# Start-up path reworked: one leading SBUF tensor with merged input DMAs, reordered seeding work on ScalarE and VectorE, and a shorter PSUM opening sequence

A Trainium2 kernel in raw Bass, reviewed for correctness before it was run.

## The reference

~~~python
import numpy as np
import jax
import jax.numpy as jnp
def _softmax(x, axis=-1):
    return jax.nn.softmax(x, axis=axis)
def _gelu(x):
    return jax.nn.gelu(x, approximate=True)
def _silu(x):
    return jax.nn.silu(x)
def _sigmoid(x):
    return jax.nn.sigmoid(x)
def _layernorm(x, axis=-1, eps=1e-05):
    m = jnp.mean(x, axis=axis, keepdims=True)
    v = jnp.var(x, axis=axis, keepdims=True)
    return (x - m) / jnp.sqrt(v + eps)
def _scatter_add(tgt, idx, src, axis=0):
    return tgt.at[idx].add(src)
def _segment_sum(src, seg, n):
    return jax.ops.segment_sum(src, seg, n)
kernel_name = 'mk_cond_resid_d2_seqx_r4_b4075b'
def setup_inputs(seed: int=0):
    np.random.seed(seed)
    _w = jnp.asarray
    def _rec_inputs():
        import jax
        import jax.numpy as jnp
        _rk = jax.random.key(seed)
        x = -0.000125 + 0.9999 * jax.random.normal(jax.random.fold_in(_rk, 1), (64, 64, 256), jnp.float32)
        _lenS = 64 - jax.random.randint(jax.random.fold_in(_rk, 7), (64,), 0, max(1, 64 // 4) + 1, jnp.int32)
        _lenS2 = 64 - jax.random.randint(jax.random.fold_in(_rk, 8), (64,), 0, max(1, 64 // 4) + 1, jnp.int32)
        cond_1024 = -0.00493535 + 1.00056 * jax.random.normal(jax.random.fold_in(_rk, 11), (64, 256), jnp.float32)
        return (x, cond_1024)
    x, cond_1024 = _rec_inputs()
    def _L0_cond_setup():
        import jax, jax.numpy as jnp
        from jax import lax
        import numpy as np
        B, T, U = (64, 128, 256)
        key = jax.random.key(seed)
        k1, k2, k3 = jax.random.split(key, 3)
        x = jax.random.normal(k1, (B, T, U), dtype=jnp.float32)
        h0 = jax.random.normal(k2, (B, U), dtype=jnp.float32)
        limit = float(np.sqrt(6.0 / (2 * U + 2 * U)))
        weight = jax.random.uniform(k3, (2 * U, 2 * U), minval=-limit, maxval=limit, dtype=jnp.float32)
        bias = jnp.zeros((2 * U,), dtype=jnp.float32)
        return {'x': x, 'h0': h0, 'weight': weight, 'bias': bias}
    _L0_cond_all = _L0_cond_setup()
    _L0_cond_in = {k: v for k, v in _L0_cond_all.items() if k in ('weight', 'bias')}
    del _L0_cond_all
    def _L1_cond_setup():
        import jax, jax.numpy as jnp
        import numpy as np
        NUM_EXPERTS = 4
        TOP_K = 2
        key = jax.random.key(seed)
        ks = jax.random.split(key, 16)
        B, L, D, E, H = (8, 192, 256, NUM_EXPERTS, 1024)
        s = 0.02
        return {'context_c': jax.random.normal(ks[0], (B, L, D), jnp.float32), 'time_cond': jax.random.normal(ks[1], (B, D), jnp.float32), 'gate_w': jax.random.normal(ks[2], (3 * D, E), jnp.float32) * s, 'gate_b': jnp.zeros((E,), jnp.float32), 'time_w': jax.random.normal(ks[3], (D, 2 * E), jnp.float32) * s, 'time_b': jnp.zeros((2 * E,), jnp.float32), 'ew1': jax.random.normal(ks[4], (E, D, H), jnp.float32) * s, 'eb1': jnp.zeros((E, H), jnp.float32), 'ew2': jax.random.normal(ks[5], (E, H, D), jnp.float32) * s, 'eb2': jnp.zeros((E, D), jnp.float32), 'sw1': jax.random.normal(ks[6], (D, H), jnp.float32) * s, 'sb1': jnp.zeros((H,), jnp.float32), 'sw2': jax.random.normal(ks[7], (H, D), jnp.float32) * s, 'sb2': jnp.zeros((D,), jnp.float32)}
    _L1_cond_all = _L1_cond_setup()
    _L1_cond_in = {k: v for k, v in _L1_cond_all.items() if k in ('gate_w', 'gate_b', 'time_w', 'time_b', 'ew1', 'eb1', 'ew2', 'eb2', 'sw1', 'sb1', 'sw2', 'sb2')}
    del _L1_cond_all
    return {'x': x, 'cond_1024': cond_1024, 'L0_cond_weight': _L0_cond_in['weight'], 'L0_cond_bias': _L0_cond_in['bias'], 'L1_cond_gate_w': _L1_cond_in['gate_w'], 'L1_cond_gate_b': _L1_cond_in['gate_b'], 'L1_cond_time_w': _L1_cond_in['time_w'], 'L1_cond_time_b': _L1_cond_in['time_b'], 'L1_cond_ew1': _L1_cond_in['ew1'], 'L1_cond_eb1': _L1_cond_in['eb1'], 'L1_cond_ew2': _L1_cond_in['ew2'], 'L1_cond_eb2': _L1_cond_in['eb2'], 'L1_cond_sw1': _L1_cond_in['sw1'], 'L1_cond_sb1': _L1_cond_in['sb1'], 'L1_cond_sw2': _L1_cond_in['sw2'], 'L1_cond_sb2': _L1_cond_in['sb2']}
def reference(x, cond_1024, L0_cond_weight, L0_cond_bias, L1_cond_gate_w, L1_cond_gate_b, L1_cond_time_w, L1_cond_time_b, L1_cond_ew1, L1_cond_eb1, L1_cond_ew2, L1_cond_eb2, L1_cond_sw1, L1_cond_sb1, L1_cond_sw2, L1_cond_sb2):
    import jax
    import jax.numpy as jnp
    def _L0_cond_ref(x, h0, weight, bias):
        import jax, jax.numpy as jnp
        from jax import lax
        import numpy as np
        B, T, U = (64, 128, 256)
        units = h0.shape[-1]
        def step(h, xt):
            cell_inputs = jnp.concatenate([xt, h], axis=-1)
            m = cell_inputs @ weight + bias
            g_act = m[:, :units]
            c_act = m[:, units:]
            c = jnp.tanh(c_act)
            g = jax.nn.sigmoid(g_act + 1.0)
            h_new = g * h + (1.0 - g) * c
            return (h_new, h_new)
        xs = jnp.swapaxes(x, 0, 1)
        _, ys = lax.scan(step, h0, xs)
        return jnp.swapaxes(ys, 0, 1)
    def _L1_cond_ref(context_c, time_cond, gate_w, gate_b, time_w, time_b, ew1, eb1, ew2, eb2, sw1, sb1, sw2, sb2):
        import jax, jax.numpy as jnp
        import numpy as np
        NUM_EXPERTS = 4
        TOP_K = 2
        B, L, D = context_c.shape
        E, K = (NUM_EXPERTS, TOP_K)
        L_head = L_wrist = L // 3
        head = context_c[:, :L_head]
        wrist = context_c[:, L_head:L_head + L_wrist]
        proprio = context_c[:, L_head + L_wrist:]
        full_agg = context_c.mean(axis=1)
        hp_agg = jnp.concatenate([head, proprio], axis=1).mean(axis=1)
        wp_agg = jnp.concatenate([wrist, proprio], axis=1).mean(axis=1)
        gate_in = jnp.concatenate([full_agg, hp_agg, wp_agg], axis=-1)
        gate_logits = gate_in @ gate_w + gate_b
        mod = jax.nn.silu(time_cond) @ time_w + time_b
        scale, shift = jnp.split(mod, 2, axis=-1)
        gate_logits = gate_logits * (1.0 + scale) + shift
        gate_scores = jax.nn.softmax(gate_logits, axis=-1)
        topk_w, topk_i = jax.lax.top_k(gate_scores, K)
        topk_w = topk_w / (topk_w.sum(axis=-1, keepdims=True) + 1e-08)
        onehot = (topk_i[..., None] == jnp.arange(E)[None, None, :]).astype(context_c.dtype)
        w_be = jnp.sum(topk_w[..., None] * onehot, axis=1)
        mask = np.ones((E, L), dtype=np.float32)
        mask[1, L_head:L_head + L_wrist] = 0.0
        mask[2, :L_head] = 0.0
        mask = jnp.asarray(mask)
        out = jnp.zeros_like(context_c)
        for e in range(E):
            h = jax.nn.gelu(context_c @ ew1[e] + eb1[e], approximate=True)
            y = h @ ew2[e] + eb2[e]
            out = out + w_be[:, e][:, None, None] * mask[e][None, :, None] * y
        shared = jax.nn.gelu(context_c @ sw1 + sb1, approximate=True) @ sw2 + sb2
        return out + shared
    x = x + _L0_cond_ref(x, cond_1024, L0_cond_weight, L0_cond_bias)
    x = x + _L1_cond_ref(x, cond_1024, L1_cond_gate_w, L1_cond_gate_b, L1_cond_time_w, L1_cond_time_b, L1_cond_ew1, L1_cond_eb1, L1_cond_ew2, L1_cond_eb2, L1_cond_sw1, L1_cond_sb1, L1_cond_sw2, L1_cond_sb2)
    return x
_drawn_inputs = setup_inputs
def setup_inputs(seed=0):
    import zlib
    import numpy as np
    out = dict(_drawn_inputs(seed))
    spreads = {'L0_cond_bias': (0.0, 0.1),
     'L1_cond_gate_b': (0.0, 0.1),
     'L1_cond_time_b': (0.0, 0.1),
     'L1_cond_eb1': (0.0, 0.378),
     'L1_cond_eb2': (0.0, 0.1),
     'L1_cond_sb1': (0.0, 0.1),
     'L1_cond_sb2': (0.0, 0.1)}
    factors = {}
    for name, (base, spread) in spreads.items():
        noise = np.random.default_rng([zlib.crc32(name.encode()), seed]).standard_normal(out[name].shape)
        drawn = base * np.exp(spread * noise) if base else spread * noise
        out[name] = jnp.asarray(drawn.astype(out[name].dtype))
    for name, factor in factors.items():
        out[name] = (out[name] * factor).astype(out[name].dtype)
    return out
~~~

## The kernel before

This version passed the check below.

Parts that the change does not touch are left out, as marked.

~~~python
from contextlib import ExitStack
import concourse.bass as bass
from concourse import mybir
F32 = mybir.dt.float32
F32R = mybir.dt.float32r
BF16 = mybir.dt.bfloat16
I32 = mybir.dt.int32
ALU = mybir.AluOpType
ACT = mybir.ActivationFunctionType
AX_X = mybir.AxisListType.X
P = 128
B = 64
T = 64
D = 256
K = D // P
E = 4
HID = 1024
NCH = HID // P
GT = 8
NG = T // GT
NS = NG + 1
QT = 4
SLOTS = 8
WIDE = 12
LAST = 10
HEAD = T // 3
PROP = T - 2 * HEAD
EARLY = [0, 5, 10]
IN_RANGE = "a slot holds the number of the one batch that took it, or 0 or 1"
PHASES = [(0, 0, LAST), (1, 0, 6), (1, 6, LAST)]
LOW_LAG = 3
MAXG = (2 * B + (SLOTS - 1) * E + 3) // SLOTS
NSLOT = MAXG * WIDE
PIECE = 512
KEEP = 448
WCOLS = K * HID
RING = 3
ORDER = [E, 0, 3, 1, 2]
PROP_AT = 2 * HEAD
RUNS = [[(0, T)], [(0, HEAD), (PROP_AT, PROP)], [(HEAD, T - HEAD)], [(0, T)]]
TOKS = [sum(length for _, length in runs) for runs in RUNS]
MASKED_EXPERT = 1
assert PROP == HEAD + 1
RUN_OF = [0, 0, 3, 1, 2]
WEIGHTS_OF = [1, 1, 2, 3, 4]
LOADS = [2, None, 3, 4, None]
NQ = len(RUN_OF)
END = NQ - 1
SHORT = 5
SPLIT, SPLIT_E = 3, 2
assert RUN_OF[SPLIT] == ORDER[SPLIT_E + 1] == MASKED_EXPERT
PER = [SLOTS, SHORT, SLOTS, WIDE, LAST]
PAIR = 2 * WIDE - 1
COLS = [TOKS[e] * p - (TOKS[e] - PROP if q == SPLIT else 0) for q, (e, p) in enumerate(zip(RUN_OF, PER))]
USED = COLS[SPLIT]
COLS[SPLIT] = USED + USED % 2
MANY = 4096
LESS = SLOTS - SHORT
FEWEST = 3
NC, NJ = 7, 8
def over(values, n):
    return [v for v in values if v < B] + [MANY] * (n - sum(v < B for v in values))
GROUP_AT = [over([SLOTS * j - LESS * a for j in range(FEWEST + a // 3, B)], NC) for a in (1, 2, 3)]
# ... lines 64 to 66 left out
NCNT = len(GROUP_AT)
FIRST_RUN = [[-1, 1, 1, 0, 0, 0, FEWEST + 1 - LESS], [1, 0, 0, 0, 0, 0, FEWEST], [1, 0, 0, 1, 0, 0, FEWEST + 1],
             [1, 0, 0, 1, 1, 0, FEWEST + 2], [1, 0, 0, 1, 1, 1, FEWEST + 3]]
START_OF = [[0] * (NCNT + 1), *FIRST_RUN[1:4], FIRST_RUN[0], FIRST_RUN[4]]
COL_OF = [0, 4, 1, 2, 3, 5]
JUMP_AT = [[SLOTS * j for j in range(1, NJ + 1)], over([SLOTS * j for j in range(1, B)], NJ),
           over([PAIR * j for j in range(1, B)], NJ), over([LAST * j for j in range(1, B)], NJ)]
JUMP = [WIDE - SLOTS, WIDE - SLOTS, 1, WIDE - LAST]
CUT_AT = [j * PAIR + WIDE - 1 for j in range(3)]
assert CUT_AT[-1] + PAIR >= B and COLS[SPLIT] <= 512
POS_AT, LIST_AT = 2, 5
C_FIRST = [2, 3, 0, 1]
FIRST_PIECES = [0, 2, 4, 1, 3, 5, 6, 7]
PIECE_AT = {3: [0], 4: [1], 5: [2, 3], 6: [4], 7: [5], GT: [6], GT + 1: [7]}
PUT_OFF = [[], [], [], [0, 1], [2, 3], [4, 5], [6, 7], [8, 9], [10, 11], [12, 13], [14, 15], [16, 17],
           [18, 20], [19, 21], [22], [23]]
X_PARTS = [[0, 1], [2], [3], []]
X_HIGH_AT = {1: [GT, GT + 1], 2: [GT + 2, GT + 3]}
DVE_LOW = {6: 2, 7: 5, 8: SLOTS}
BOUNDS_AT = {9: (1, 2), 10: (3, 4), 11: (5,)}
C_TRI = 0
C_IOTA = C_TRI + B
C_BIDX = C_IOTA + NSLOT
C_EIGHTS = C_BIDX + 1
C_TIE = C_EIGHTS + NCNT * NC
C_CUM = C_TIE + E * E
C_JUMP = C_CUM + (NQ + 1) * (NCNT + 1)
C_BY = C_JUMP + E * NJ
C_CUT = C_BY + E
C_MASK = C_CUT + len(CUT_AT)
C_END = C_MASK + 2
S_B1, S_B2, S_GW, S_TW, S_GB, S_TB, S_B0 = 0, 40, 50, 74, 90, 94, 102
S_END = 106
def cond_resid_kernel(nc, x, w0, w_exp, small, consts, out):
    ctx = ExitStack()
    with ctx:
        def sb(name, shape, dt=F32):
            return ctx.enter_context(nc.sbuf_tensor(name, shape, dt))
        def psum(name, shape):
            return ctx.enter_context(nc.psum_tensor(name, shape, F32))
        def sem(name):
            return ctx.enter_context(nc.semaphore(name))
        acc = sb("acc", [P, K, T, B])
        x_hl = sb("x_hl", [P, 2, K, T, B], F32R)
        w_buf = [sb(f"w_buf{i}", [P, 2, 2 * WCOLS], F32R) for i in range(2)]
        shared_buf = sb("shared_buf", [P, 4096], F32R)
        xg = shared_buf[:].rearrange("p (i s k n) -> p i s k n", i=2, s=2, k=K)
        wx = shared_buf[:, 0:2048].rearrange("p (s k n) -> p s k n", s=2, k=K)
        y_all = sb("y_all", [P, 1536])
        wh = y_all[:].bitcast(BF16).rearrange("p (i k n) -> p i k n", i=3, k=K)
        y_w = y_all[:, 0:1024].rearrange("p (k n) -> p k n", k=K)
        agg = y_all[:, 640:640 + 3 * K * B].rearrange("p (i k b) -> p i k b", i=3, k=K)
        pick = y_all[0:B, 0:NSLOT]
        pick_w = y_all[0:B, NSLOT:2 * NSLOT]
        raw_w0 = acc[:, 0, 32:64, :].rearrange("p t b -> p (t b)").rearrange("p (k n) -> p k n", n=2 * D)
        stage = sb("stage", [P, RING, PIECE])
        g_f = sb("g_f", [P, 2, 512])
        g_hi = sb("g_hi", [P, 2, 512], F32R)
        g_lo = sb("g_lo", [P, 2, 512], F32R)
        uc = sb("uc", [P, 2, K, B])
        d_t = sb("d_t", [P, K, B])
        first = sb("first", [P, S_END + 2 * K * B])
        par = first[:, 0:S_END]
        h_f = first[:, S_END:S_END + 2 * K * B].rearrange("p (i k b) -> p i k b", i=2, k=K)
        h_r = sb("h_r", [P, K, B])
        h_b = sb("h_b", [P, 3, K, B], BF16)
        seg = sb("seg", [P, 3, K, B])
        con = sb("con", [P, C_END])
        turn = sb("turn", [P, 2])
        gs = sb("gs", [P, 96])
        w_col, w_bias = gs[:, 0:LAST], gs[:, LAST:2 * LAST]
        bias_z = gs[:, 82:82 + 2 * K]
        silu = con[:, 0:K * B]
        rest = g_f
# ... lines 141 to 143 left out
        cum = h_r[:, 1, 0:(NQ + 1) * (NCNT + 1)].rearrange("p (q e) -> p q e", q=NQ + 1)
        slot_w = uc[:].rearrange("p i k b -> p (i k b)")[:, 0:NSLOT]
        slot_b = h_f[0:1].rearrange("p i k b -> p (i k b)")[:, 0:WIDE + NSLOT].bitcast(I32)
        starts = gs[:, 30:30 + NQ + 1].bitcast(I32)
        zy = psum("zy", [P, 3 * K, 512])
        zb = zy[:, 0:4].rearrange("p (i a) (m t b) -> p i a m t b", i=2, m=2, t=QT)
        hp = [psum(f"hp{i}", [P, 512]) for i in range(2)]
        yp = [zy[:, 4 + k] for k in range(K)]
        gp, lists = zy[:, 0], zy[:, 1]
        y_rest = zy[:, 0]
        y_last = [zy[:, 2 + k] for k in range(K)]
        mod_f = gs[0:B, 0:8]
        logit = gs[0:B, 8:12]
# ... lines 157 to 166 left out
        cnt = gs[:, 65:65 + NCNT]
        ngr = gs[:, 72:72 + NCNT + 1]
        start_f = gs[:, 51:51 + NQ + 1]
        full = start_f[:, COL_OF[1]:COL_OF[1] + 1]
        more = gs[0:B, 22:22 + NJ]
        past = gs[0:B, 57:58]
        gslot = gs[0:B, 60:64]
        before = gs[0:B, 86:86 + E]
        cut = gs[0:B, 90:91]
        gslot2 = gs[0:B, 91:92]
        cut3 = gs[0:B, 92:92 + len(CUT_AT)]
        cmp_w = slot_w[0:B, :]
        s_first, s_wx, s_wh, s_con = (sem(n) for n in ("s_first", "s_wx", "s_wh", "s_con"))
        s_x0, s_x4, s_x1, s_x2, s_out = (sem(n) for n in ("s_x0", "s_x4", "s_x1", "s_x2", "s_out"))
        piece_in = [sem(f"piece_in{i}") for i in range(RING)]
        wx_hi, wx_split, bias_ready, warm_ready = (
            sem(n) for n in ("wx_hi", "wx_split", "bias_ready", "warm_ready"))
        opened, seeded_first, seeded_next, seeded = (sem(n) for n in ("opened", "seeded_first", "seeded_next", "seeded"))
        wh_first, wh_rest, wh_mid, wh_split = (
            sem(n) for n in ("wh_first", "wh_rest", "wh_mid", "wh_split"))
        x4_hi, x4_done = sem("x4_hi"), sem("x4_done")
        piece_hi, piece_done = sem("piece_hi"), sem("piece_done")
        raw_read, xs_hi, xa_hi, xs_done = (sem(n) for n in ("raw_read", "xs_hi", "xa_hi", "xs_done"))
        c_done, tanh_c = sem("c_done"), sem("tanh_c")
        z_done, tanh_done, d_done, q_done, h_done = (sem(n) for n in ("z_done", "tanh_done", "d_done", "q_done", "h_done"))
        h1_done, hr_done, h2_done, h3_done = (sem(n) for n in ("h1_done", "hr_done", "h2_done", "h3_done"))
        x1_sum, x1_hi, x1a_hi, x1_done, seg_done = (sem(n) for n in ("x1_sum", "x1_hi", "x1a_hi", "x1_done", "seg_done"))
        l1_done, l2_done, part_done, y_read = sem("l1_done"), sem("l2_done"), sem("part_done"), sem("y_read")
        gelu_done, ghi_done, glo_done = sem("gelu_done"), sem("ghi_done"), sem("glo_done")
        silu_t, silu_done, mod_mm = sem("silu_t"), sem("silu_done"), sem("mod_mm")
        agg_done, gate_mm, nmax_done, exp_done = sem("agg_done"), sem("gate_mm"), sem("nmax_done"), sem("exp_done")
        sel_done, pos_mm, starts_done, pick_done, list_mm, batches_done = (
            sem(n) for n in ("sel_done", "pos_mm", "starts_done", "pick_done", "list_mm", "batches_done"))
        pick_w_done, weight_mm = sem("pick_w_done"), sem("weight_mm")
        dve_math = sem("dve_math")
        gather_done, yw_done, add_done = sem("gather_done"), sem("yw_done"), sem("add_done")
        head_ready, out_ready = sem("head_ready"), sem("out_ready")
        col_done, w_ready, yw_last = sem("col_done"), sem("w_ready"), sem("yw_last")
        NP = 2 * WCOLS // PIECE
        def w_of(i):
# ... lines 207 to 220 left out
        def y_bank(r):
            return [zy[:, bass.ds(((r + 1) % 2) * K + 2 + k, 1), :].rearrange("p i n -> p (i n)") for k in range(K)]
        def steps_of(q):
            if isinstance(q, int) and q in (0, NS - 1):
# ... lines 225 to 241 left out
        def tokens_of(t, run, b):
            first, length = run
            return flat(t[..., first:first + length, bass.ds(b, 1)])
        def half_of(t, par, b):
            return flat(t[..., bass.ds(par * PROP_AT, PROP), bass.ds(b, 1)])
        def runs_of(e):
            at = [sum(length for _, length in RUNS[e][:i]) for i in range(len(RUNS[e]))]
            return [(run, slice(a, a + run[1])) for run, a in zip(RUNS[e], at)]
        def slot_cols(q, s):
            n = TOKS[RUN_OF[q]]
            return slice(s * n, USED if q == SPLIT and s == WIDE - 1 else (s + 1) * n)
        block = ctx.enter_context(nc.Block())
        @block.sync
        def _(sp):
            sp.dma_start(raw_w0[:, K:2 * K], w0[:, K * 2 * D:2 * K * 2 * D].rearrange("p (k n) -> p k n", k=K)).then_inc(s_wh, 16)
            sp.dma_start(acc[:, :, 0:QT], x[:, :, 0:QT]).then_inc(s_x0, 16)
            sp.dma_start(acc[:, :, QT:GT], x[:, :, QT:GT]).then_inc(s_x4, 16)
            sp.dma_start(acc[:, :, GT:T // 2], x[:, :, GT:T // 2]).then_inc(s_x1, 16)
            for n in range(len(ORDER) * NP):
                if n == RING:
                    sp.wait_ge(wx_split, K)
                    sp.wait_ge(wh_split, K)
                    sp.wait_ge(raw_read, 1)
                    sp.dma_start(acc[:, :, T // 2:T], x[:, :, T // 2:T]).then_inc(s_x2, 16)
                    sp.dma_start(con[:], consts).then_inc(s_con, 16)
                if n >= RING:
                    sp.wait_ge(piece_done, n - RING + 1)
                sp.dma_start(stage[:, n % RING], w_exp[ORDER[n // NP], :, piece_at(n)]).then_inc(piece_in[n % RING], 16)
            sp.wait_ge(head_ready, 1)
            sp.dma_start(out[:, :, 0:HEAD], acc[:, :, 0:HEAD]).then_inc(s_out, 16)
            for k in range(K):
                sp.wait_ge(out_ready, k + 1)
                sp.dma_start(out[:, k, HEAD:T], acc[:, k, HEAD:T]).then_inc(s_out, 16)
            sp.wait_ge(s_out, 16 * (1 + K))
        @block.gpsimd
        def _(pool):
            def x_low(s):
                pool.tensor_tensor(x_hl[:, 1, :, bass.ds(s, 1), :], acc[:, :, bass.ds(s, 1), :],
                                   x_hl[:, 0, :, bass.ds(s, 1), :].bitcast(F32), ALU.subtract).then_inc(xs_done, 1)
            def split_x(s, own):
                pool.tensor_copy(x_hl[:, 0, :, bass.ds(s, 1), :], acc[:, :, bass.ds(s, 1), :]).then_inc(xs_hi, 1)
                pool.wait_ge(xs_hi, own)
                x_low(s)
            def add_h(s, i, late=False):
                a = acc[:, :, bass.ds(s, 1), :].rearrange("p k t b -> p k (t b)")
                hi = x_hl[:, 0, :, bass.ds(s, 1), :].rearrange("p k t b -> p k (t b)")
                lo = x_hl[:, 1, :, bass.ds(s, 1), :].rearrange("p k t b -> p k (t b)")
                pool.wait_ge(h3_done if late else h_done, s + 2)
                pool.tensor_tensor(hi, a, h_f[:, 1 - i % 2], ALU.add).then_inc(x1_hi, 1)
                pool.tensor_tensor(a, a, h_f[:, 1 - i % 2], ALU.add).then_inc(x1_sum, 1)
                pool.wait_ge(x1_sum, s + 1)
                pool.tensor_tensor(lo, a, hi.bitcast(F32), ALU.subtract).then_inc(x1_done, 1)
            def head_sum(s):
                a = acc[:, :, s, :]
                pool.wait_ge(h3_done, s + 2)
                pool.tensor_tensor(a, a, h_f[:, 1 - s % 2], ALU.add).then_inc(x1_sum, 1)
            def head_low(s):
                pool.wait_ge(x1a_hi, s + 1)
                pool.tensor_tensor(x_hl[:, 1, :, s, :], acc[:, :, s, :], x_hl[:, 0, :, s, :].bitcast(F32),
                                   ALU.subtract).then_inc(x1_done, 1)
            def add_seg(s, nth):
# ... lines 303 to 380 left out
        def first_z(a):
            return hp[a][:, 0:2 * K * B].rearrange("p (k t b) -> p k t b", k=K, t=2)
        def z_of(s, i, buf, a):
            if isinstance(s, int) and s < 2:
# ... lines 385 to 387 left out
        def _(act):
            def seed(buf, done):
                act.activation(zy[:, 2 * buf:2 * buf + 2].rearrange("p a (m n) -> p (a m) n", m=K),
                               bias_z.unsqueeze(2).to_broadcast([P, 2 * K, QT * B]), ACT.Copy).then_inc(done, 1)
            def seed_next(a):
                act.activation(zb[:, 0, a, :, 2:QT].rearrange("p m t b -> p m (t b)"),
                               bias_z[:, a * K:(a + 1) * K].unsqueeze(2).to_broadcast([P, K, (QT - 2) * B]), ACT.Copy).then_inc(seeded_next, 1)
            def seed_half(buf, a, done):
                act.activation(zy[:, 2 * buf + a].rearrange("p (m n) -> p m n", m=K),
                               bias_z[:, a * K:(a + 1) * K].unsqueeze(2).to_broadcast([P, K, QT * B]), ACT.Copy).then_inc(done, 1)
            def tanh(s, i, buf):
                act.wait_ge(c_done, s + 1)
                act.activation(uc[:, 1], z_of(s, i, buf, 1), ACT.Tanh).then_inc(tanh_c, 1)
                act.wait_ge(z_done, s + 1)
                act.activation(uc[:, 0], z_of(s, i, buf, 0), ACT.Tanh, scale=0.5).then_inc(tanh_done, 1)
                if i % QT == QT - 1:
                    act.wait_ge(tanh_c, s + 1)
                    act.wait_ge(tanh_done, s + 1)
                    seed(buf, seeded)
            def gelu_chunk(g, j, e, n, very_first=False, keep=False):
                c = g * NCH + j
                act.wait_ge(l1_done, c + 1)
                if not very_first:
                    act.wait_ge(glo_done, c - 3 if keep and j >= 2 else c - 1)
                act.activation(raw_of(j, n, keep), hp[j % 2][:, 0:n], ACT.Gelu_apprx_tanh,
                               bias=par[:, S_B1 + e * NCH + j:S_B1 + e * NCH + j + 1]).then_inc(gelu_done, 1)
                act.wait_ge(gelu_done, c + 1)
                if keep:
                    act.wait_ge(l2_done, c - NCH + 1)
                elif not very_first:
                    act.wait_ge(l2_done, c - 1)
                act.activation(chunk_of(j, n, keep)[0], raw_of(j, n, keep), ACT.Copy).then_inc(ghi_done, 1)
            def x_high(t):
                act.activation(x_hl[:, 0, :, t, :], acc[:, :, t, :], ACT.Copy).then_inc(xa_hi, 1)
            def piece_high(n):
                act.wait_ge(piece_in[n % RING], 16 * (n // RING + 1))
                act.activation(w_of(n // NP)[:, 0, piece_at(n)], stage[:, n % RING], ACT.Copy).then_inc(piece_hi, 1)
            act.dma_start(first[:, 0:S_END + K * B], small).then_inc(s_first, 16)
            act.dma_start(raw_w0[:, 0:K], w0[:, 0:K * 2 * D].rearrange("p (k n) -> p k n", k=K)).then_inc(s_wx, 16)
            act.wait_ge(warm_ready, 1)
            act.activation(gs[:, 64:65], gs[:, 65:66], ACT.Gelu_apprx_tanh)
            act.wait_ge(s_first, 16)
            act.activation(uc[:, 0], h_f[:, 0], ACT.Tanh, scale=0.5).then_inc(silu_t, 1)
            act.wait_ge(opened, 1)
            act.activation(hp[1][:, 0:2 * K * B].rearrange("p (k n) -> p k n", k=K),
                           par[:, S_B0 + K:S_B0 + 2 * K].unsqueeze(2).to_broadcast([P, K, 2 * B]), ACT.Copy).then_inc(seeded_first, 1)
            act.wait_ge(s_wh, 16)
            for k in range(K):
                act.activation(wh[:, 0, k], raw_w0[:, K + k], ACT.Copy).then_inc(wh_first, 1)
            act.wait_ge(bias_ready, 1)
            act.wait_ge(opened, 2)
            seed_next(1)
            for k in range(K):
                act.wait_ge(wh_rest, k + 1)
                act.activation(wh[:, 1, k], rest[:, k], ACT.Copy).then_inc(wh_mid, 1)
            for i in range(GT):
                tanh(i, i, i // QT)
                if i == 0:
                    seed_next(0)
                    act.wait_ge(s_wx, 16)
                    for k in range(K):
                        act.activation(wx[:, 0, k], raw_w0[:, k], ACT.Copy).then_inc(wx_hi, 1)
                if i == 1:
                    act.wait_ge(s_x4, 16)
                    act.activation(x_hl[:, 0, :, QT:GT], acc[:, :, QT:GT], ACT.Copy).then_inc(x4_hi, 1)
                    act.wait_ge(opened, 3)
                    seed_half(1, 0, seeded_next)
# ... lines 455 to 459 left out
                if i:
                    act.wait_ge(x1_sum, i)
                    act.activation(x_hl[:, 0, :, i - 1, :], acc[:, :, i - 1, :], ACT.Copy).then_inc(x1a_hi, 1)
                for n in PIECE_AT.get(i, []):
                    piece_high(n)
# ... lines 465 to 517 left out
            for i in range(1, len(PHASES)):
# ... lines 519 to 523 left out
                for s in range(a, b):
                    c = slice(s * n, (s + 1) * n)
                    bank = y_rest if i == 2 else zy[:, bass.ds((sv[NQ] % 2) * K + 2 + k, 1), :].rearrange("p i n -> p (i n)")
                    act.activation(y_w[:, k, c], bank[:, c], ACT.Identity, bias=w_bias[:, s:s + 1],
                                   scale=w_col[:, s:s + 1]).then_inc(yw_last, 1)
        @block.vector
        def _(dve):
# ... lines 531 to 545 left out
            def split_state(s, h):
# ... lines 547 to 552 left out
                dve.tensor_tensor(h_b[:, 2], h_r[:], h_b[:, 1], ALU.subtract).then_inc(h3_done, 1)
            def cell(s, i, first=False):
                dve.wait_ge(tanh_c, s + 1)
                dve.wait_ge(h_done, s + 1)
                dve.tensor_tensor(d_t[:], h_f[:, i % 2], uc[:, 1], ALU.subtract).then_inc(d_done, 1)
                dve.wait_ge(d_done, s + 1)
                dve.wait_ge(tanh_done, s + 1)
                dve.scalar_tensor_tensor(out=d_t[:], in0=uc[:, 0], scalar=1.0, in1=d_t[:],
                                         op0=ALU.add, op1=ALU.mult).then_inc(q_done, 1)
                dve.wait_ge(q_done, s + 1)
                dve.scalar_tensor_tensor(out=h_b[:, 0], in0=d_t[:], scalar=0.5, in1=uc[:, 1],
                                         op0=ALU.mult, op1=ALU.add).then_inc(h1_done, 1)
                if not first:
                    dve.wait_ge(x1_sum, s - 1)
                dve.scalar_tensor_tensor(out=h_f[:, 1 - i % 2], in0=d_t[:], scalar=0.5, in1=uc[:, 1],
                                         op0=ALU.mult, op1=ALU.add).then_inc(h_done, 1)
                split_state(s, h_f[:, 1 - i % 2])
            def shared_out(g, y):
                dve.wait_ge(l2_done, (g + 1) * NCH)
                dve.wait_ge(x1_done, T if isinstance(g, int) and g == NS - 1 else g * GT + QT)
                for k in range(K):
                    a = acc[:, k, steps_of(g), :].rearrange("p t b -> p (t b)")
                    last = dve.scalar_tensor_tensor(out=a, in0=y[k][:, 0:width(g)], scalar=par[:, S_B2 + E * K + k:S_B2 + E * K + k + 1],
                                                    in1=a, op0=ALU.add, op1=ALU.add)
                last.then_inc(y_read, 1)
            dve.memset(gs[:, 65:66], 0.0).then_inc(warm_ready, 1)
            dve.wait_ge(s_first, 16)
            dve.tensor_scalar(bias_z[:, 0:K], par[:, S_B0:S_B0 + K], 1.0, None, ALU.add)
            dve.tensor_copy(bias_z[:, K:2 * K], par[:, S_B0 + K:S_B0 + 2 * K]).then_inc(bias_ready, 1)
            dve.wait_ge(opened, 1)
            dve.tensor_scalar(hp[0][:, 0:2 * K * B].rearrange("p (k n) -> p k n", k=K),
                              par[:, S_B0:S_B0 + K].unsqueeze(2).to_broadcast([P, K, 2 * B]), 1.0, None, ALU.add).then_inc(seeded_first, 1)
            for state in (h_done, h1_done, h2_done, hr_done, h3_done):
                dve.sem_inc(state, 1)
            dve.sem_inc(xs_done, QT)
            dve.wait_ge(silu_t, 1)
            link(dve.scalar_tensor_tensor(out=uc[:, 1], in0=uc[:, 0], scalar=1.0, in1=h_f[:, 0], op0=ALU.add, op1=ALU.mult))
            dve.tensor_scalar(silu, uc[:, 1], 0.5, None, ALU.mult).then_inc(silu_done, 1)
            for k in range(K):
                dve.wait_ge(wh_first, k + 1)
                dve.tensor_tensor(rest[:, k], raw_w0[:, K + k], wh[:, 0, k], ALU.subtract).then_inc(wh_rest, 1)
            for k in range(K):
                dve.wait_ge(wh_mid, k + 1)
                dve.tensor_tensor(wh[:, 2, k], rest[:, k], wh[:, 1, k], ALU.subtract).then_inc(wh_split, 1)
            for i in range(GT):
                cell(i, i, i < 2)
                if i < K:
                    dve.wait_ge(wx_hi, i + 1)
                    dve.tensor_tensor(wx[:, 1, i], raw_w0[:, i], wx[:, 0, i].bitcast(F32), ALU.subtract).then_inc(wx_split, 1)
                if i == K:
                    dve.wait_ge(x4_hi, 1)
                    dve.tensor_tensor(x_hl[:, 1, :, QT:GT].rearrange("p k t b -> p k (t b)"),
                                      acc[:, :, QT:GT].rearrange("p k t b -> p k (t b)"),
                                      x_hl[:, 0, :, QT:GT].rearrange("p k t b -> p k (t b)").bitcast(F32), ALU.subtract).then_inc(x4_done, 1)
                if i == 1:
                    dve.wait_ge(mod_mm, 1)
                    dve.tensor_tensor(mod_f, yp[0][0:B, 0:2 * E], par[0:B, S_TB:S_TB + 8], ALU.add)
                for n in PIECE_AT.get(i, []):
                    piece_low(n)
# ... lines 612 to 640 left out
            def gate_means():
# ... lines 642 to 646 left out
                link(dve.tensor_scalar(agg[:, 0], agg[:, 0], 1.0 / T, None, ALU.mult))
                dve.tensor_scalar(agg[:, 1:3], agg[:, 1:3], 1.0 / (HEAD + PROP), None, ALU.mult).then_inc(agg_done, 1)
            def gate_logits():
                dve.wait_ge(gate_mm, 1)
# ... lines 651 to 653 left out
                link(dve.tensor_reduce(nmax, logit, AX_X, ALU.max))
                dve.tensor_scalar(nmax, nmax, -1.0, None, ALU.mult).then_inc(nmax_done, 1)
            def gate_choice():
                dve.wait_ge(exp_done, 1)
# ... lines 658 to 667 left out
                link(dve.tensor_reduce(rank, rank4, AX_X, ALU.add))
                dve.tensor_scalar(sel, rank, 1.5, None, ALU.is_lt).then_inc(sel_done, 1)
                dve.wait_ge(sel_done, 1)
                link(dve.tensor_tensor(wsel, sel, score, ALU.mult))
# ... lines 672 to 720 left out
            def gather_first():
# ... lines 722 to 725 left out
                for j, upto in DVE_LOW.items():
# ... lines 727 to 733 left out
                    split_lo(c // NCH, c % NCH, width(c // NCH))
            dve.wait_ge(s_con, 16)
            iota = con[0:B, C_IOTA:C_IOTA + NSLOT]
            gate_means()
# ... lines 738 to 812 left out
            def finish_last(r, q, bs):
# ... lines 814 to 816 left out
                dve.wait_ge(col_done, 1)
                dve.tensor_scalar(w_bias, w_col, par[:, S_B2 + e * K + 1:S_B2 + e * K + 2], None, ALU.mult).then_inc(w_ready, 1)
                for i, (k, a, b) in enumerate(PHASES):
                    if i == 0:
# ... lines 821 to 844 left out
            for q in range(NQ):
                n = COLS[q]
                keep = q == END
                with dve.Fori(sv[q], sv[q + 1]) as r:
# ... lines 849 to 853 left out
                    with dve.Else():
                        for j in range(2, NCH):
# ... lines 856 to 859 left out
                            if q == END and j == NCH - 2:
                                dve.wait_ge(add_done, (r + 1) * WIDE + 1)
                                dve.sem_inc(head_ready, 1)
                            if LOADS[q] is not None:
                                for m in (pieces_at(1) if j == 2 else []) + pieces_at(j):
                                    piece_low(LOADS[q] * NP + m)
# ... lines 866 to 880 left out
        def _(pe):
# ... lines 882 to 894 left out
                    o = zb[:, 1, m // 2, m % 2].rearrange("p t b -> p (t b)")
                    for k in range(K):
                        mm(o, wx[:, w, k, m * P:(m + 1) * P], x_hl[:, part, k, QT:GT, :], False)
            def x_direct(s, m):
                z = first_z(m // 2) if s == 0 else zb[:, 0, m // 2, :, s:s + 2]
                for k in range(K):
                    last = mm(z[:, m % 2].rearrange("p t b -> p (t b)"), raw_w0[:, k, m * P:(m + 1) * P],
                              acc[:, k, s:s + 2].rearrange("p t b -> p (t b)"), False, k == K - 1)
                return last
            def first_step():
                pe.wait_ge(seeded_first, 2)
                pe.wait_ge(s_first, 16)
                pe.wait_ge(s_wh, 16)
                for m in C_FIRST:
                    for k in range(K):
                        mm(z_of(0, 0, 0, m // 2)[:, m % 2], raw_w0[:, K + k, m * P:(m + 1) * P], h_f[:, 0, k], False)
                pe.wait_ge(s_wx, 16)
                pe.wait_ge(s_x0, 16)
                for m in C_FIRST:
                    last = x_direct(0, m)
                    if m == 2 * K - 1:
                        last.then_inc(c_done, 1)
                last.then_inc(z_done, 1)
            def h_part(s, i, buf):
                for a, ready in enumerate((h1_done, h2_done, h3_done)):
                    pe.wait_ge(ready, s + 1)
                    for m in C_FIRST:
# ... lines 922 to 928 left out
            def layer1(g, j, w, src, n, very_first=False):
# ... lines 930 to 932 left out
                for k in range(K):
                    o = k * HID + j * P
                    hi, lo = src(0, k), src(1, k)
                    mm(hp[j % 2][:, 0:n], w[:, 0, o:o + P], hi, k == 0)
                    mm(hp[j % 2][:, 0:n], w[:, 1, o:o + P], hi, False)
                    last = mm(hp[j % 2][:, 0:n], w[:, 0, o:o + P], lo, False, k == K - 1)
                last.then_inc(l1_done, 1)
            def layer2(g, j, w, y, n):
# ... lines 941 to 957 left out
                for part in range(2):
                    mm(y[i][:, c], w[:, part, o:o + P], kept(0, j, n)[:, c], j + part == 0)
            def phase_lo(i, j, w, y, n):
                k, a, b = PHASES[i]
                o = WCOLS + j * D + k * P
                c = slice(a * n // LAST, b * n // LAST)
                return mm(y[i][:, c], w[:, 0, o:o + P], kept(1, j, n)[:, c], False, j == NCH - 1)
            def group_src(g):
                return lambda part, k: x_hl[:, part, k, steps_of(g), :]
            y0 = yp
            pe.wait_ge(seg_done, 1)
            none = seg[:].rearrange("p s k b -> p (s k b)").bitcast(BF16)
            for i, bank in enumerate([hp[0], hp[1], zy[:, 4], zy[:, 5], zy[:, 0], zy[:, 1]] + [zy[:, 2], zy[:, 3]] * 3):
                last = mm(bank[:, 0:512], none[:, 0:P], none[:, 0:512], True, True)
                if i in (1, 5, 11):
                    last.then_inc(opened, 1)
            def steps(g, last_group=False):
                head = g if isinstance(g, int) and g < 2 else None
                for i in range(GT):
                    s = g * GT + i
                    if head == 0 and i == 0:
                        first_step()
                    else:
                        if head == 0 and i == 1:
                            pe.wait_ge(wh_split, K)
                        h_part(s, i, i // QT)
                        if head == 0 and i == 1:
                            pe.wait_ge(silu_done, 1)
                            for k in range(K):
                                last = mm(yp[0][0:B, 0:2 * E], silu[:, k * B:(k + 1) * B], par[:, S_TW + 2 * E * k:S_TW + 2 * E * (k + 1)],
                                          k == 0, k == K - 1)
                            last.then_inc(mod_mm, 1)
                    q, j = chunk_at(g, i)
                    if head != 0 and j:
                        if head == 1 and i == 0:
                            pe.wait_ge(piece_done, 6)
                        layer1(q, j, w_of(0), group_src(q), width(q))
                    if head == 0 and i == 0:
                        pe.wait_ge(seeded_next, 1)
                        for m in range(K, 2 * K):
                            x_direct(2, m)
                    elif head == 0 and i == 1:
                        pe.wait_ge(seeded_next, 2)
                        for m in range(K):
                            last = x_direct(2, m)
                        last.then_inc(raw_read, 1)
                    elif head == 0 and i == 2:
                        pe.wait_ge(seeded_next, 3)
                        pe.wait_ge(x4_hi, 1)
# ... lines 1007 to 1011 left out
                        x_next(0, 0, [2, 3])
                    elif head == 0 and i == 3:
                        pe.wait_ge(x4_done, 1)
                        x_next(1, 0, [2, 3])
# ... lines 1016 to 1141 left out
def kernel(**inputs):
    import numpy as np
    import concourse.bacc as bacc
    from concourse.bass_utils import run_bass_kernel_spmd
    def rows(a, n):
        a = np.asarray(a)
        return np.ascontiguousarray(a.reshape(n, P, -1).transpose(1, 0, 2).reshape(P, -1))
    g = {k: np.asarray(v) for k, v in inputs.items()}
    pre = "L1_cond_"
    x = g["x"].transpose(2, 1, 0).reshape(K, P, T, B).transpose(1, 0, 2, 3)
    cond = g["cond_1024"].T.reshape(K, P, B).transpose(1, 0, 2)
    w0 = rows(g["L0_cond_weight"], 2 * K)
    w1 = list(g[pre + "ew1"]) + [g[pre + "sw1"]]
    w2 = list(g[pre + "ew2"]) + [g[pre + "sw2"]]
    w_exp = np.stack([np.concatenate([rows(a, K), rows(b, NCH)], axis=1) for a, b in zip(w1, w2)])
    b1 = np.concatenate([rows(a, NCH) for a in [*g[pre + "eb1"], g[pre + "sb1"]]], axis=1)
    b2 = np.concatenate([rows(a, K) for a in [*g[pre + "eb2"], g[pre + "sb2"]]], axis=1)
    routed = np.array(ORDER[1:])
    both = np.concatenate([routed, E + routed])
    small = np.concatenate([
        b1, b2, rows(g[pre + "gate_w"][:, routed], 3 * K), rows(g[pre + "time_w"][:, both], K),
        np.broadcast_to(g[pre + "gate_b"][routed], (P, E)), np.broadcast_to(g[pre + "time_b"][both], (P, 2 * E)),
        rows(g["L0_cond_bias"], 2 * K), cond.reshape(P, K * B)], axis=1)
    consts = np.zeros((P, C_END), np.float32)
    consts[0:B, C_TRI:C_TRI + B] = np.triu(np.ones((B, B)), 1)
    consts[:, C_IOTA:C_IOTA + NSLOT] = np.arange(NSLOT)
    consts[:, C_BIDX] = np.arange(P)
    consts[:, C_EIGHTS:C_EIGHTS + NCNT * NC] = np.array(GROUP_AT).ravel()
    consts[:, C_JUMP:C_JUMP + E * NJ] = np.array(JUMP_AT).ravel()
    consts[:, C_BY:C_BY + E] = JUMP
    consts[:, C_CUT:C_CUT + len(CUT_AT)] = CUT_AT
    consts[:, C_MASK + 1] = 1.0
    consts[:, C_TIE:C_TIE + E * E] = (routed[None, :] < routed[:, None]).ravel()
    consts[:, C_CUM:C_CUM + (NQ + 1) * (NCNT + 1)] = np.array(START_OF).ravel()
    nc = bacc.Bacc("TRN2", target_bir_lowering=False, num_devices=1)
    arrays, args = {}, []
    for name, a in (("x", x), ("w0", w0), ("w_exp", w_exp), ("small", small), ("consts", consts)):
        a = np.ascontiguousarray(a)
        arrays[f"in_{name}"] = a
        args.append(nc.dram_tensor(f"in_{name}", a.shape, mybir.dt.from_np(a.dtype), kind="ExternalInput").ap())
    args.append(nc.dram_tensor("out_y", (P, K, T, B), F32, kind="ExternalOutput").ap())
    cond_resid_kernel(nc, *args)
    r = run_bass_kernel_spmd(nc, [arrays], core_ids=[0])
    y = r.results[0]["out_y"]
    return np.ascontiguousarray(y.transpose(3, 2, 1, 0).reshape(B, T, K * P))
~~~

## The change

The change shortens the time to the first recurrent step. The state half of the gate weights, the parameters and the initial state are placed side by side in one SBUF tensor, so that one DMA with one semaphore brings in everything the first matmuls need. ScalarE and VectorE seed the first PSUM banks before their less urgent start-up work. TensorE runs nine opening matmuls instead of twelve.

~~~diff
--- before.py
+++ after.py
@@ -96,18 +96,20 @@
 C_MASK = C_CUT + len(CUT_AT)
 C_END = C_MASK + 2
 S_B1, S_B2, S_GW, S_TW, S_GB, S_TB, S_B0 = 0, 40, 50, 74, 90, 94, 102
 S_END = 106
-def cond_resid_kernel(nc, x, w0, w_exp, small, consts, out):
+def cond_resid_kernel(nc, x, w0, head, w_exp, consts, out):
     ctx = ExitStack()
     with ctx:
         def sb(name, shape, dt=F32):
             return ctx.enter_context(nc.sbuf_tensor(name, shape, dt))
         def psum(name, shape):
             return ctx.enter_context(nc.psum_tensor(name, shape, F32))
         def sem(name):
             return ctx.enter_context(nc.semaphore(name))
-        acc = sb("acc", [P, K, T, B])
+        START = K * T * B
+        lead = sb("lead", [P, START + S_END + 2 * K * B])
+        acc = lead[:, 0:START].rearrange("p (k t b) -> p k t b", k=K, t=T)
         x_hl = sb("x_hl", [P, 2, K, T, B], F32R)
         w_buf = [sb(f"w_buf{i}", [P, 2, 2 * WCOLS], F32R) for i in range(2)]
         shared_buf = sb("shared_buf", [P, 4096], F32R)
         xg = shared_buf[:].rearrange("p (i s k n) -> p i s k n", i=2, s=2, k=K)
@@ -117,16 +119,16 @@
         y_w = y_all[:, 0:1024].rearrange("p (k n) -> p k n", k=K)
         agg = y_all[:, 640:640 + 3 * K * B].rearrange("p (i k b) -> p i k b", i=3, k=K)
         pick = y_all[0:B, 0:NSLOT]
         pick_w = y_all[0:B, NSLOT:2 * NSLOT]
-        raw_w0 = acc[:, 0, 32:64, :].rearrange("p t b -> p (t b)").rearrange("p (k n) -> p k n", n=2 * D)
+        raw_w0 = lead[:, START - 2 * K * 2 * D:START].rearrange("p (k n) -> p k n", n=2 * D)
         stage = sb("stage", [P, RING, PIECE])
         g_f = sb("g_f", [P, 2, 512])
         g_hi = sb("g_hi", [P, 2, 512], F32R)
         g_lo = sb("g_lo", [P, 2, 512], F32R)
         uc = sb("uc", [P, 2, K, B])
         d_t = sb("d_t", [P, K, B])
-        first = sb("first", [P, S_END + 2 * K * B])
+        first = lead[:, START:START + S_END + 2 * K * B]
         par = first[:, 0:S_END]
         h_f = first[:, S_END:S_END + 2 * K * B].rearrange("p (i k b) -> p i k b", i=2, k=K)
         h_r = sb("h_r", [P, K, B])
         h_b = sb("h_b", [P, 3, K, B], BF16)
@@ -175,9 +177,9 @@
         cut = gs[0:B, 90:91]
         gslot2 = gs[0:B, 91:92]
         cut3 = gs[0:B, 92:92 + len(CUT_AT)]
         cmp_w = slot_w[0:B, :]
-        s_first, s_wx, s_wh, s_con = (sem(n) for n in ("s_first", "s_wx", "s_wh", "s_con"))
+        s_first, s_wx, s_con = (sem(n) for n in ("s_first", "s_wx", "s_con"))
         s_x0, s_x4, s_x1, s_x2, s_out = (sem(n) for n in ("s_x0", "s_x4", "s_x1", "s_x2", "s_out"))
         piece_in = [sem(f"piece_in{i}") for i in range(RING)]
         wx_hi, wx_split, bias_ready, warm_ready = (
             sem(n) for n in ("wx_hi", "wx_split", "bias_ready", "warm_ready"))
@@ -252,9 +254,10 @@
             return slice(s * n, USED if q == SPLIT and s == WIDE - 1 else (s + 1) * n)
         block = ctx.enter_context(nc.Block())
         @block.sync
         def _(sp):
-            sp.dma_start(raw_w0[:, K:2 * K], w0[:, K * 2 * D:2 * K * 2 * D].rearrange("p (k n) -> p k n", k=K)).then_inc(s_wh, 16)
+            sp.dma_start(lead[:, START - K * 2 * D:START + S_END + K * B], head).then_inc(s_first, 16)
+            sp.dma_start(raw_w0[:, 0:K], w0.rearrange("p (k n) -> p k n", k=K)).then_inc(s_wx, 16)
             sp.dma_start(acc[:, :, 0:QT], x[:, :, 0:QT]).then_inc(s_x0, 16)
             sp.dma_start(acc[:, :, QT:GT], x[:, :, QT:GT]).then_inc(s_x4, 16)
             sp.dma_start(acc[:, :, GT:T // 2], x[:, :, GT:T // 2]).then_inc(s_x1, 16)
             for n in range(len(ORDER) * NP):
@@ -421,18 +424,15 @@
                 act.activation(x_hl[:, 0, :, t, :], acc[:, :, t, :], ACT.Copy).then_inc(xa_hi, 1)
             def piece_high(n):
                 act.wait_ge(piece_in[n % RING], 16 * (n // RING + 1))
                 act.activation(w_of(n // NP)[:, 0, piece_at(n)], stage[:, n % RING], ACT.Copy).then_inc(piece_hi, 1)
-            act.dma_start(first[:, 0:S_END + K * B], small).then_inc(s_first, 16)
-            act.dma_start(raw_w0[:, 0:K], w0[:, 0:K * 2 * D].rearrange("p (k n) -> p k n", k=K)).then_inc(s_wx, 16)
             act.wait_ge(warm_ready, 1)
             act.activation(gs[:, 64:65], gs[:, 65:66], ACT.Gelu_apprx_tanh)
             act.wait_ge(s_first, 16)
-            act.activation(uc[:, 0], h_f[:, 0], ACT.Tanh, scale=0.5).then_inc(silu_t, 1)
             act.wait_ge(opened, 1)
             act.activation(hp[1][:, 0:2 * K * B].rearrange("p (k n) -> p k n", k=K),
                            par[:, S_B0 + K:S_B0 + 2 * K].unsqueeze(2).to_broadcast([P, K, 2 * B]), ACT.Copy).then_inc(seeded_first, 1)
-            act.wait_ge(s_wh, 16)
+            act.activation(uc[:, 0], h_f[:, 0], ACT.Tanh, scale=0.5).then_inc(silu_t, 1)
             for k in range(K):
                 act.activation(wh[:, 0, k], raw_w0[:, K + k], ACT.Copy).then_inc(wh_first, 1)
             act.wait_ge(bias_ready, 1)
             act.wait_ge(opened, 2)
@@ -576,13 +576,13 @@
                                                     in1=a, op0=ALU.add, op1=ALU.add)
                 last.then_inc(y_read, 1)
             dve.memset(gs[:, 65:66], 0.0).then_inc(warm_ready, 1)
             dve.wait_ge(s_first, 16)
-            dve.tensor_scalar(bias_z[:, 0:K], par[:, S_B0:S_B0 + K], 1.0, None, ALU.add)
-            dve.tensor_copy(bias_z[:, K:2 * K], par[:, S_B0 + K:S_B0 + 2 * K]).then_inc(bias_ready, 1)
             dve.wait_ge(opened, 1)
             dve.tensor_scalar(hp[0][:, 0:2 * K * B].rearrange("p (k n) -> p k n", k=K),
                               par[:, S_B0:S_B0 + K].unsqueeze(2).to_broadcast([P, K, 2 * B]), 1.0, None, ALU.add).then_inc(seeded_first, 1)
+            dve.tensor_scalar(bias_z[:, 0:K], par[:, S_B0:S_B0 + K], 1.0, None, ALU.add)
+            dve.tensor_copy(bias_z[:, K:2 * K], par[:, S_B0 + K:S_B0 + 2 * K]).then_inc(bias_ready, 1)
             for state in (h_done, h1_done, h2_done, hr_done, h3_done):
                 dve.sem_inc(state, 1)
             dve.sem_inc(xs_done, QT)
             dve.wait_ge(silu_t, 1)
@@ -903,9 +903,8 @@
                 return last
             def first_step():
                 pe.wait_ge(seeded_first, 2)
                 pe.wait_ge(s_first, 16)
-                pe.wait_ge(s_wh, 16)
                 for m in C_FIRST:
                     for k in range(K):
                         mm(z_of(0, 0, 0, m // 2)[:, m % 2], raw_w0[:, K + k, m * P:(m + 1) * P], h_f[:, 0, k], False)
                 pe.wait_ge(s_wx, 16)
@@ -966,11 +965,11 @@
                 return lambda part, k: x_hl[:, part, k, steps_of(g), :]
             y0 = yp
             pe.wait_ge(seg_done, 1)
             none = seg[:].rearrange("p s k b -> p (s k b)").bitcast(BF16)
-            for i, bank in enumerate([hp[0], hp[1], zy[:, 4], zy[:, 5], zy[:, 0], zy[:, 1]] + [zy[:, 2], zy[:, 3]] * 3):
+            for i, bank in enumerate([hp[0], hp[1], zy[:, 4], zy[:, 5], zy[:, 0], zy[:, 1]] + [zy[:, 2], zy[:, 3], zy[:, 2]]):
                 last = mm(bank[:, 0:512], none[:, 0:P], none[:, 0:512], True, True)
-                if i in (1, 5, 11):
+                if i in (1, 5, 8):
                     last.then_inc(opened, 1)
             def steps(g, last_group=False):
                 head = g if isinstance(g, int) and g < 2 else None
                 for i in range(GT):
@@ -1161,8 +1160,9 @@
     small = np.concatenate([
         b1, b2, rows(g[pre + "gate_w"][:, routed], 3 * K), rows(g[pre + "time_w"][:, both], K),
         np.broadcast_to(g[pre + "gate_b"][routed], (P, E)), np.broadcast_to(g[pre + "time_b"][both], (P, 2 * E)),
         rows(g["L0_cond_bias"], 2 * K), cond.reshape(P, K * B)], axis=1)
+    head = np.concatenate([w0[:, K * 2 * D:], small], axis=1)
     consts = np.zeros((P, C_END), np.float32)
     consts[0:B, C_TRI:C_TRI + B] = np.triu(np.ones((B, B)), 1)
     consts[:, C_IOTA:C_IOTA + NSLOT] = np.arange(NSLOT)
     consts[:, C_BIDX] = np.arange(P)
@@ -1174,9 +1174,9 @@
     consts[:, C_TIE:C_TIE + E * E] = (routed[None, :] < routed[:, None]).ravel()
     consts[:, C_CUM:C_CUM + (NQ + 1) * (NCNT + 1)] = np.array(START_OF).ravel()
     nc = bacc.Bacc("TRN2", target_bir_lowering=False, num_devices=1)
     arrays, args = {}, []
-    for name, a in (("x", x), ("w0", w0), ("w_exp", w_exp), ("small", small), ("consts", consts)):
+    for name, a in (("x", x), ("w0", w0[:, 0:K * 2 * D]), ("head", head), ("w_exp", w_exp), ("consts", consts)):
         a = np.ascontiguousarray(a)
         arrays[f"in_{name}"] = a
         args.append(nc.dram_tensor(f"in_{name}", a.shape, mybir.dt.from_np(a.dtype), kind="ExternalInput").ap())
     args.append(nc.dram_tensor("out_y", (P, K, T, B), F32, kind="ExternalOutput").ap())
~~~

## The check

The check is the build for the chip, then a run in the instruction-level simulator with its race detector on. The run must end, and the outputs must be finite and agree with the reference within bounds. The ways it can end:

A. it passes
B. a data race: two accesses to the same memory (SBUF, PSUM or DRAM) that nothing orders, a PSUM bank conflict among them
C. a semaphore race: a wait that different increments can meet, or an increment or clear that is not ordered with a wait and can change what the wait sees
D. deadlock or hang: instructions wait on each other for ever, whether the build finds the cycle, the simulator stops, or the run times out
E. NaN or inf turns up in an output or on the way
F. wrong values: finite, but they differ from the reference by more than the check allows
G. a read of memory that was never written or still holds another tile's data, or an access out of bounds
H. the build refuses the kernel: no space, an operand or instruction that the hardware rules do not allow, or a check of the builder such as low-precision accumulation
I. the chip stops the program with an error

## The review, before the run

**Layout of `lead`.** `START` = 2·64·64 = 8192. `acc` takes columns 0–8191 and `first` takes 8192–8553 (106 + 256 = 362). `raw_w0` takes 6144–8191, viewed as [4, 512]. Its half `K:2K` is 7168–8191, which ends where `par` begins. The head DMA writes `START - K*2*D` to `START + S_END + K*B`, which is 7168–8425, or 1258 columns. On the host, `head` has 1024 columns of `w0[:, K*2*D:]` plus 106 + 128 from `small`, also 1258 and in the same order. The other DMA moves [P, 1024] viewed as [P, 2, 512] into `raw_w0[:, 0:K]`. Signature and argument order agree: x, w0, head, w_exp, consts, out.

**Moved scratch.** `raw_w0` used to lie over `acc[:, 0, 32:64]` and now lies over `acc[:, 1, 32:64]`. The early x loads stop at `T // 2`; for k=1 that is column 4096 + 2048 = 6144, so they do not touch it. The load that overwrites it, `acc[:, :, T // 2:T]`, still waits on `wx_split` K, `wh_split` K and `raw_read` 1.
- Every reader is behind those waits: TensorE by program order before `raw_read`, ScalarE through `wh_first` and `wx_hi` into VectorE, and VectorE through its two split counters.
- The write-after-write against both weight DMAs is covered, because those chains begin with waits on `s_first` and `s_wx`.

**Removal of `s_wh`.** The three shown uses (SP, ScalarE, `first_step`) are all gone. ScalarE passes `act.wait_ge(s_first, 16)` before the `wh` copies. `first_step` waits on `s_first` before it reads `raw_w0[:, K + k]`. VectorE reads that half only after `wh_first`. `s_first` has one DMA and every shown wait asks for the full 16, so no partial count is accepted.

**ScalarE and VectorE order.** The silu tanh now follows the `hp[1]` seed. That seed waits on `opened` 1, which needs only TensorE and `seg_done`, so VectorE's `silu_t` wait adds no cycle.
- `uc` is rewritten by `tanh(0)` only after ScalarE has waited on `wh_rest`, which VectorE issues after the silu work, as before.
- `bias_z` moves after the `hp[0]` seed. Its readers, `seed_next` and later seeds, still come after `bias_ready`.
- `seeded_first` still receives exactly two increments and is waited at 2.

**Opening matmuls.** The list is hp0, hp1, zy4, zy5, zy0, zy1, zy2, zy3, zy2, with indices 0–8. Increments at 1, 5 and 8 give three counts.
- `opened` 1 follows both hp banks and 2 follows zy0 and zy1.
- Count 3 comes at index 8, after zy3 at index 7; matmuls complete in order.
- Each bank still gets a full 512-column `first_mm` write of zeros. As the Trainium skill's PSUM page states, this leaves the `has_written` bits set, so later non-first matmuls add onto the ScalarE or VectorE seeds. The dropped repeats changed no value.

**`acc` and `first` as views.** They are now access patterns instead of tensor handles. Partial indexing, `rearrange` and `bitcast` on views are already used for `zb`, `h_f`, `raw_w0` and `gs` slices. Dynamic slicing of views has a precedent in `tokens_of`. The strides of `acc` remain 4096, 64, 1, so `p t b -> p (t b)` still merges. All operands start at partition 0 and are 4-byte aligned.

**Space.** The sum is unchanged: 32768 + 1448 = 34216 bytes. Since 32768 is a multiple of any likely padding, rounding costs the same. The budget is tight but does not grow.

**Names.** `head` inside `steps` is local to that function. The SP function reads the parameter.

**Numerics.** Same operands and same arithmetic; only placement and issue order change.

**Least trusted place.** The relocation of `raw_w0` together with `acc` becoming a view is the weakest point, because parts of the code that use `acc` are not shown. An early scratch use of `acc[:, 1, 32:64]`, or an operation only a tensor handle supports, would break it. Nothing shown suggests either.

Chances: A 93%, B 2%, C 1%, D 1%, E 0.5%, F 0.5%, G 0.5%, H 1%, I 0.5%.

Forecast: A.

## The result

The version passed the check. It also gave the right result on a Trainium2 chip.

## Which parts matter

Each of these was run through the same check:

- the change without its part at lines 121 to 179 (from `raw_w0 = acc[:, 0, 32:64, :].rearrange("p t b -> p (t b)").rearrange("`) of the kernel before: was refused by the build ("AssertionError: ran out of SBUF while allocating tensor con (dt.float32[128, 434]); need 1736B, have 736B (base=228608, top=229344) /   line 1183, in kernel: cond_resid_kernel(nc, *args) /   line 136, in cond_resid_kernel: con = sb("con", [P, C_END])")

## Why

**Space, the one place a run decides.** `lead` is `[P, START + S_END + 2 * K * B]`, which is 8192 + 362 = 8554 columns, or 34216 bytes per partition. The old `acc` and `first` took 32768 + 1448, the same sum. The change without its part at lines 121 to 179 kept `first` as a tensor of its own beside the enlarged `lead`. That build was refused: `con` needed 1736 bytes and had 736, so it was 1000 short. Turning `first` into a view of `lead` gives back 1448 bytes, which is more than the shortage. With `lead` so enlarged, `first` cannot stay a tensor of its own.

**The merged DMA.** It writes columns 7168 to 8425 of `lead`: 1024 columns of weights, 106 of parameters and 128 of initial state. The host builds `head` in that order with the same 1258 columns. `raw_w0[:, K:2 * K]` is columns 7168–8191, and `par` begins at 8192, so both meet the transfer exactly.

Leaving `raw_w0` over `acc[:, 0, 32:64]` would have put that half at columns 3072–4095. The head DMA never writes there, so the first weight copies would read unwritten memory (not run; the run above was refused before anything executed).

**Reuse of the scratch.** `raw_w0` now lies over k=1, t=32 to 63, from column 6144. The early x loads stop at `T // 2`, which is column 6144 for k=1, so they end where it starts. The load that overwrites it still waits on `wx_split`, `wh_split` and `raw_read`. Those cover the VectorE and TensorE readers, and the ScalarE copies through `wx_hi` and `wh_first`. Dropping the wait on `raw_read` would leave the x load unordered with TensorE's last reads of `raw_w0` (not run).

**One semaphore for two former ones.** Every printed reader that stood behind `s_wh` now stands behind `s_first`:
- ScalarE has `act.wait_ge(s_first, 16)` before its seeds and its `wh` copies.
- `first_step` has `pe.wait_ge(s_first, 16)`.
- VectorE reads the weights after `wh_first`.

In the printed code only one DMA increments `s_first`, and the waits ask for all 16. Had the weights and `small` stayed in two separate DMAs but shared one semaphore, 16 would no longer have meant that all had landed (not run).

**Reordered seeds.** On ScalarE the order is now the `hp[1]` seed, then the tanh that raises `silu_t`. On VectorE it is the `hp[0]` seed, then `bias_z`, then `dve.wait_ge(silu_t, 1)`. `first_step` needs `seeded_first` at 2, and both increments stand before anything that waits on `silu_t`. The `opened` 1 that both seeds wait for comes from TensorE's opening loop, ahead of `first_step`, so no cycle closes. `bias_ready` still follows the write of `bias_z`, and ScalarE waits for it before `seed_next(1)`.

**Opening matmuls.** The list has nine entries, so the last index is 8. The change of `i in (1, 5, 11)` to `(1, 5, 8)` keeps three increments. With 11 left in, the third would never be made, and `act.wait_ge(opened, 3)` would wait for ever (not run). Banks 2 and 3 are both written by index 8, and every bank still gets its full-width first matmul; the printed seeds wait for the count that follows it.

**Not settled.** The single run with a part left out speaks only about SBUF space. The rest is read from the code and agrees with the clean pass. The lines left out, including other uses of `acc`, are covered by the pass and the chip run alone.

## On a chip

The Trainium skill's PSUM page says that data and `has_written` bits survive from the previous kernel on a core within a process, so what a seeded bank left out of the shortened opening loop would do depends on that earlier state. By the code no bank is left out, since each of the eight banks gets a full-width first matmul, and the chip run gave the right result.

## The review in hindsight

The forecast was right. The steps that decided it were the column arithmetic for `lead`, `head` and `raw_w0`, and the check that each former `s_wh` reader stands behind `s_first`. The count of `opened` over nine matmuls closed the likeliest hang.

The space step, "The sum is unchanged: 32768 + 1448 = 34216 bytes", was borne out by the run with a part left out. With a second copy of the 1448 bytes the build ran 1000 bytes short at `con`. The review called the budget tight without a figure; that run supplied one. The doubt named last, about `acc` as a view and its use in lines left out, was closed by the pass itself. No real flaw shows.

## What to carry to other kernels

When separate tensors are merged into one so that a single DMA can fill them, make the old names views of the merged tensor and add up the bytes: one leftover allocation of 1448 bytes was enough for the build to refuse this kernel. Compute the column range of the transfer, of the host array and of every view, and check that scratch moved by the merge is clear of loads issued early. When a semaphore is dropped, find a full-count wait on the surviving one ahead of each former reader. When a list that drives increments is shortened, recount the indices that increment.
